# Engine split of the transposed-softmax copies out of PSUM in the two multi-head attention stages

A Trainium2 kernel in raw Bass, reviewed for correctness before it was run.

## The reference

~~~python
import numpy as np
import jax
import jax.numpy as jnp
def _softmax(x, axis=-1):
    return jax.nn.softmax(x, axis=axis)
def _gelu(x):
    return jax.nn.gelu(x, approximate=True)
def _silu(x):
    return jax.nn.silu(x)
def _sigmoid(x):
    return jax.nn.sigmoid(x)
def _layernorm(x, axis=-1, eps=1e-05):
    m = jnp.mean(x, axis=axis, keepdims=True)
    v = jnp.var(x, axis=axis, keepdims=True)
    return (x - m) / jnp.sqrt(v + eps)
def _scatter_add(tgt, idx, src, axis=0):
    return tgt.at[idx].add(src)
def _segment_sum(src, seg, n):
    return jax.ops.segment_sum(src, seg, n)
kernel_name = 'mk_conv_attn_hybrid_d4_conv_nchw512_r4_17d616'
def setup_inputs(seed: int=0):
    np.random.seed(seed)
    _w = jnp.asarray
    def _rec_inputs():
        import jax
        import jax.numpy as jnp
        _gk = jax.random.key(seed)
        x = -0.0003929 + 0.9999 * jax.random.normal(jax.random.fold_in(_gk, 1), (8, 128, 16, 16), jnp.float32)
        return x
    x = _rec_inputs()
    def _L0_conv_setup():
        import jax, jax.numpy as jnp
        import numpy as np
        key = jax.random.key(seed)
        k1, k2, k3, k4, k5 = jax.random.split(key, 5)
        B, C, H, W = (8, 128, 16, 16)
        mid = C // 8
        x = jax.random.normal(k1, (B, C, H, W), dtype=jnp.float32)
        Wb = jax.random.normal(k2, (mid, C), dtype=jnp.float32) * (1.0 / np.sqrt(C))
        Wc = jax.random.normal(k3, (mid, C), dtype=jnp.float32) * (1.0 / np.sqrt(C))
        Wd = jax.random.normal(k4, (C, C), dtype=jnp.float32) * (1.0 / np.sqrt(C))
        gamma = jax.random.normal(k5, (1,), dtype=jnp.float32)
        return {'x': x, 'Wb': Wb, 'Wc': Wc, 'Wd': Wd, 'gamma': gamma}
    _L0_conv_all = _L0_conv_setup()
    _L0_conv_in = {k: v for k, v in _L0_conv_all.items() if k in ('Wb', 'Wc', 'Wd', 'gamma')}
    del _L0_conv_all
    def _L1_conv_setup():
        import jax, jax.numpy as jnp
        import numpy as np
        NUM_HEADS = 8
        key = jax.random.key(seed)
        k1, k2, k3 = jax.random.split(key, 3)
        B, C, H, W = (16, 128, 32, 32)
        x = jax.random.normal(k1, (B, C, H, W), dtype=jnp.float32)
        W_qkv = jax.random.normal(k2, (3 * C, C), dtype=jnp.float32) * (2.0 / (3 * C)) ** 0.5
        b_qkv = jnp.zeros((3 * C,), dtype=jnp.float32)
        W_proj = jax.random.normal(k3, (C, C), dtype=jnp.float32) * (2.0 / C) ** 0.5
        b_proj = jnp.zeros((C,), dtype=jnp.float32)
        return {'x': x, 'W_qkv': W_qkv, 'b_qkv': b_qkv, 'W_proj': W_proj, 'b_proj': b_proj}
    _L1_conv_all = _L1_conv_setup()
    _L1_conv_in = {k: v for k, v in _L1_conv_all.items() if k in ('W_qkv', 'b_qkv', 'W_proj', 'b_proj')}
    del _L1_conv_all
    def _L2_attn_setup():
        import jax, jax.numpy as jnp
        import numpy as np
        key = jax.random.key(seed)
        x = jax.random.normal(key, (4, 1024, 128), dtype=jnp.float32)
        return {'x': x}
    _L2_attn_all = _L2_attn_setup()
    _L2_attn_in = {k: v for k, v in _L2_attn_all.items() if k in ()}
    del _L2_attn_all
    def _L2_ffn_setup():
        import jax, jax.numpy as jnp
        import numpy as np
        K = 2
        key = jax.random.key(seed)
        ks = jax.random.split(key, 6)
        B, T, d, E, dff = (2, 512, 128, 8, 512)
        x = jax.random.normal(ks[0], (B, T, d), dtype=jnp.float32)
        Wg = jax.random.normal(ks[1], (d, E), dtype=jnp.float32) * 0.02
        W1 = jax.random.normal(ks[2], (E, d, dff), dtype=jnp.float32) * 0.02
        b1 = jnp.zeros((E, dff), dtype=jnp.float32)
        W2 = jax.random.normal(ks[3], (E, dff, d), dtype=jnp.float32) * 0.02
        b2 = jnp.zeros((E, d), dtype=jnp.float32)
        return {'x': x, 'Wg': Wg, 'W1': W1, 'b1': b1, 'W2': W2, 'b2': b2}
    _L2_ffn_all = _L2_ffn_setup()
    _L2_ffn_in = {k: v for k, v in _L2_ffn_all.items() if k in ('Wg', 'W1', 'b1', 'W2', 'b2')}
    del _L2_ffn_all
    def _L3_attn_setup():
        import jax, jax.numpy as jnp
        import numpy as np
        B, T, D, H, C, WIN = (2, 512, 128, 8, 16, 32)
        EPS = 1e-06
        def _rms_norm(x, w):
            norm = jax.lax.rsqrt(jnp.mean(x * x, axis=-1, keepdims=True) + EPS)
            return x * norm * w
        def _apply_rope(x, cos_p, sin_p):
            half = x.shape[-1] // 2
            x1, x2 = (x[..., :half], x[..., half:])
            rotated = jnp.concatenate([-x2, x1], axis=-1)
            return x * cos_p + rotated * sin_p
        key = jax.random.key(seed)
        ks = jax.random.split(key, 5)
        h = jax.random.normal(ks[0], (B, T, D), dtype=jnp.float32)
        inv_freq = 1.0 / 10000.0 ** (jnp.arange(0, C, 2, dtype=jnp.float32) / C)
        pos = jnp.arange(T, dtype=jnp.float32)
        freqs = pos[:, None] * inv_freq[None, :]
        emb = jnp.concatenate([freqs, freqs], axis=-1)
        rope_cos = jnp.cos(emb)
        rope_sin = jnp.sin(emb)
        scale = 0.02
        W_q = jax.random.normal(ks[1], (D, H * C), dtype=jnp.float32) * scale
        W_k = jax.random.normal(ks[2], (D, H * C), dtype=jnp.float32) * scale
        W_v = jax.random.normal(ks[3], (D, H * C), dtype=jnp.float32) * scale
        W_o = jax.random.normal(ks[4], (H * C, D), dtype=jnp.float32) * scale
        q_norm_w = jnp.ones((C,), dtype=jnp.float32)
        k_norm_w = jnp.ones((C,), dtype=jnp.float32)
        return {'h': h, 'rope_cos': rope_cos, 'rope_sin': rope_sin, 'W_q': W_q, 'W_k': W_k, 'W_v': W_v, 'W_o': W_o, 'q_norm_w': q_norm_w, 'k_norm_w': k_norm_w}
    _L3_attn_all = _L3_attn_setup()
    _L3_attn_in = {k: v for k, v in _L3_attn_all.items() if k in ('rope_cos', 'rope_sin', 'W_q', 'W_k', 'W_v', 'W_o', 'q_norm_w', 'k_norm_w')}
    del _L3_attn_all
    def _L3_ffn_setup():
        import jax, jax.numpy as jnp
        import numpy as np
        B, T, D = (4, 256, 128)
        E, TOP_K, H = (8, 2, 64)
        key = jax.random.key(seed)
        ks = jax.random.split(key, 8)
        s = 0.02
        return {'x': jax.random.normal(ks[0], (B, T, D), dtype=jnp.float32), 'router': jax.random.normal(ks[1], (D, E), dtype=jnp.float32) * s, 'shared_gate': jax.random.normal(ks[2], (D, H), dtype=jnp.float32) * s, 'shared_up': jax.random.normal(ks[3], (D, H), dtype=jnp.float32) * s, 'shared_down': jax.random.normal(ks[4], (H, D), dtype=jnp.float32) * s, 'W_gate': jax.random.normal(ks[5], (E, D, H), dtype=jnp.float32) * s, 'W_up': jax.random.normal(ks[6], (E, D, H), dtype=jnp.float32) * s, 'W_down': jax.random.normal(ks[7], (E, H, D), dtype=jnp.float32) * s}
    _L3_ffn_all = _L3_ffn_setup()
    _L3_ffn_in = {k: v for k, v in _L3_ffn_all.items() if k in ('router', 'shared_gate', 'shared_up', 'shared_down', 'W_gate', 'W_up', 'W_down')}
    del _L3_ffn_all
    return {'x': x, 'L0_conv_Wb': _L0_conv_in['Wb'], 'L0_conv_Wc': _L0_conv_in['Wc'], 'L0_conv_Wd': _L0_conv_in['Wd'], 'L0_conv_gamma': _L0_conv_in['gamma'], 'L1_conv_W_qkv': _L1_conv_in['W_qkv'], 'L1_conv_b_qkv': _L1_conv_in['b_qkv'], 'L1_conv_W_proj': _L1_conv_in['W_proj'], 'L1_conv_b_proj': _L1_conv_in['b_proj'], 'L2_ffn_Wg': _L2_ffn_in['Wg'], 'L2_ffn_W1': _L2_ffn_in['W1'], 'L2_ffn_b1': _L2_ffn_in['b1'], 'L2_ffn_W2': _L2_ffn_in['W2'], 'L2_ffn_b2': _L2_ffn_in['b2'], 'L3_attn_rope_cos': _L3_attn_in['rope_cos'], 'L3_attn_rope_sin': _L3_attn_in['rope_sin'], 'L3_attn_W_q': _L3_attn_in['W_q'], 'L3_attn_W_k': _L3_attn_in['W_k'], 'L3_attn_W_v': _L3_attn_in['W_v'], 'L3_attn_W_o': _L3_attn_in['W_o'], 'L3_attn_q_norm_w': _L3_attn_in['q_norm_w'], 'L3_attn_k_norm_w': _L3_attn_in['k_norm_w'], 'L3_ffn_router': _L3_ffn_in['router'], 'L3_ffn_shared_gate': _L3_ffn_in['shared_gate'], 'L3_ffn_shared_up': _L3_ffn_in['shared_up'], 'L3_ffn_shared_down': _L3_ffn_in['shared_down'], 'L3_ffn_W_gate': _L3_ffn_in['W_gate'], 'L3_ffn_W_up': _L3_ffn_in['W_up'], 'L3_ffn_W_down': _L3_ffn_in['W_down']}
def reference(x, L0_conv_Wb, L0_conv_Wc, L0_conv_Wd, L0_conv_gamma, L1_conv_W_qkv, L1_conv_b_qkv, L1_conv_W_proj, L1_conv_b_proj, L2_ffn_Wg, L2_ffn_W1, L2_ffn_b1, L2_ffn_W2, L2_ffn_b2, L3_attn_rope_cos, L3_attn_rope_sin, L3_attn_W_q, L3_attn_W_k, L3_attn_W_v, L3_attn_W_o, L3_attn_q_norm_w, L3_attn_k_norm_w, L3_ffn_router, L3_ffn_shared_gate, L3_ffn_shared_up, L3_ffn_shared_down, L3_ffn_W_gate, L3_ffn_W_up, L3_ffn_W_down):
    import jax
    import jax.numpy as jnp
    def _L0_conv_ref(x, Wb, Wc, Wd, gamma):
        import jax, jax.numpy as jnp
        import numpy as np
        B, C, H, W = x.shape
        N = H * W
        xf = x.reshape(B, C, N)
        b = jnp.einsum('mc,bcn->bnm', Wb, xf)
        c = jnp.einsum('mc,bcn->bmn', Wc, xf)
        d = jnp.einsum('oc,bcn->bno', Wd, xf)
        attn = jax.nn.softmax(jnp.einsum('bnm,bmk->bnk', b, c), axis=-1)
        out = jnp.einsum('bnk,bko->bno', attn, d)
        out = out.transpose(0, 2, 1).reshape(B, C, H, W)
        return gamma * out + x
    def _L1_conv_ref(x, W_qkv, b_qkv, W_proj, b_proj):
        import jax, jax.numpy as jnp
        import numpy as np
        NUM_HEADS = 8
        B, C, H, W = x.shape
        N = H * W
        heads = NUM_HEADS
        head_dim = C // heads
        scale = head_dim ** (-0.5)
        qkv = jnp.einsum('bchw,oc->bohw', x, W_qkv) + b_qkv[None, :, None, None]
        qkv = qkv.reshape(B, 3, heads, head_dim, N)
        q, k, v = (qkv[:, 0], qkv[:, 1], qkv[:, 2])
        q = jnp.swapaxes(q, -1, -2)
        v = jnp.swapaxes(v, -1, -2)
        attn = jnp.einsum('bhnd,bhdm->bhnm', q, k) * scale
        attn = jax.nn.softmax(attn, axis=-1)
        out = jnp.einsum('bhnm,bhmd->bhnd', attn, v)
        out = jnp.swapaxes(out, -1, -2)
        out = out.reshape(B, C, H, W)
        out = jnp.einsum('bchw,oc->bohw', out, W_proj) + b_proj[None, :, None, None]
        return out
    def _L2_attn_ref(x):
        import jax, jax.numpy as jnp
        import numpy as np
        raw_weights = jnp.einsum('btk,bsk->bts', x, x)
        weights = jax.nn.softmax(raw_weights, axis=2)
        y = jnp.einsum('bts,bsk->btk', weights, x)
        return y
    def _L2_ffn_ref(x, Wg, W1, b1, W2, b2):
        import jax, jax.numpy as jnp
        import numpy as np
        K = 2
        logits = jnp.einsum('btd,de->bte', x, Wg)
        probs = jax.nn.softmax(logits, axis=-1)
        top_p, _top_i = jax.lax.top_k(probs, K)
        top_p = top_p / jnp.sum(top_p, axis=-1, keepdims=True)
        b2_sum = jnp.sum(b2, axis=0)
        out = jnp.zeros_like(x)
        for i in range(K):
            w_in = x * top_p[..., i:i + 1]
            h = jax.nn.gelu(jnp.einsum('btd,edf->ebtf', w_in, W1) + b1[:, None, None, :], approximate=False)
            out = out + jnp.einsum('ebtf,efd->btd', h, W2) + b2_sum
        return out
    def _L3_attn_ref(h, rope_cos, rope_sin, W_q, W_k, W_v, W_o, q_norm_w, k_norm_w):
        import jax, jax.numpy as jnp
        import numpy as np
        B, T, D, H, C, WIN = (2, 512, 128, 8, 16, 32)
        EPS = 1e-06
        def _rms_norm(x, w):
            norm = jax.lax.rsqrt(jnp.mean(x * x, axis=-1, keepdims=True) + EPS)
            return x * norm * w
        def _apply_rope(x, cos_p, sin_p):
            half = x.shape[-1] // 2
            x1, x2 = (x[..., :half], x[..., half:])
            rotated = jnp.concatenate([-x2, x1], axis=-1)
            return x * cos_p + rotated * sin_p
        Bx, Tx, _ = h.shape
        q = (h @ W_q).reshape(Bx, Tx, H, C)
        k = (h @ W_k).reshape(Bx, Tx, H, C)
        v = (h @ W_v).reshape(Bx, Tx, H, C)
        q = _rms_norm(q, q_norm_w)
        k = _rms_norm(k, k_norm_w)
        positions = jnp.arange(Tx)
        cos_p = rope_cos[positions]
        sin_p = rope_sin[positions]
        q = _apply_rope(q.transpose(0, 2, 1, 3), cos_p, sin_p).transpose(0, 2, 1, 3)
        k = _apply_rope(k.transpose(0, 2, 1, 3), cos_p, sin_p).transpose(0, 2, 1, 3)
        i = positions[:, None]
        j = positions[None, :]
        sw_mask = (j <= i) & (j > i - WIN)
        logits = jnp.einsum('bthc,bshc->bhts', q, k) / np.sqrt(C).astype(np.float32)
        logits = jnp.where(sw_mask[None, None], logits, jnp.float32(-jnp.inf))
        attn = jax.nn.softmax(logits, axis=-1)
        out = jnp.einsum('bhts,bshc->bthc', attn, v).reshape(Bx, Tx, H * C)
        return out @ W_o
    def _L3_ffn_ref(x, router, shared_gate, shared_up, shared_down, W_gate, W_up, W_down):
        import jax, jax.numpy as jnp
        import numpy as np
        B, T, D = (4, 256, 128)
        E, TOP_K, H = (8, 2, 64)
        b, t, d = x.shape
        n = b * t
        x_flat = x.reshape(n, d)
        shared_out = jax.nn.silu(x_flat @ shared_gate) * (x_flat @ shared_up) @ shared_down
        probs = jax.nn.softmax(x_flat @ router, axis=-1)
        topk_scores, topk_idx = jax.lax.top_k(probs, TOP_K)
        combine = jnp.zeros((n, E), dtype=x.dtype)
        combine = combine.at[jnp.arange(n)[:, None], topk_idx].set(topk_scores)
        gate = jax.nn.silu(jnp.einsum('nd,edh->enh', x_flat, W_gate))
        up = jnp.einsum('nd,edh->enh', x_flat, W_up)
        y = jnp.einsum('enh,ehd->end', gate * up, W_down)
        routed_out = jnp.einsum('ne,end->nd', combine, y)
        return (shared_out + routed_out).reshape(b, t, d)
    def _gn(v, G=32, eps=1e-05):
        B_, C_, H_, W_ = v.shape
        g = v.reshape(B_, G, C_ // G, H_, W_)
        m = jnp.mean(g, axis=(2, 3, 4), keepdims=True)
        s = jnp.var(g, axis=(2, 3, 4), keepdims=True)
        return ((g - m) / jnp.sqrt(s + eps)).reshape(v.shape)
    def _ln_c(v, eps=1e-06):
        m = jnp.mean(v, axis=1, keepdims=True)
        s = jnp.var(v, axis=1, keepdims=True)
        return (v - m) / jnp.sqrt(s + eps)
    def _ln_t(v, eps=1e-05):
        m = jnp.mean(v, axis=-1, keepdims=True)
        s = jnp.var(v, axis=-1, keepdims=True)
        return (v - m) / jnp.sqrt(s + eps)
    def _to_tokens(v):
        B_, C_, H_, W_ = v.shape
        return v.reshape(B_, C_, H_ * W_).transpose(0, 2, 1)
    def _from_tokens(t, like):
        B_, C_, H_, W_ = like.shape
        return t.transpose(0, 2, 1).reshape(B_, C_, H_, W_)
    x = _L0_conv_ref(x, L0_conv_Wb, L0_conv_Wc, L0_conv_Wd, L0_conv_gamma)
    x = x + _L1_conv_ref(_gn(x), L1_conv_W_qkv, L1_conv_b_qkv, L1_conv_W_proj, L1_conv_b_proj)
    t = _to_tokens(x)
    t = t + _L2_attn_ref(_ln_t(t))
    t = t + _L2_ffn_ref(_ln_t(t), L2_ffn_Wg, L2_ffn_W1, L2_ffn_b1, L2_ffn_W2, L2_ffn_b2)
    t = t + _L3_attn_ref(_ln_t(t), L3_attn_rope_cos, L3_attn_rope_sin, L3_attn_W_q, L3_attn_W_k, L3_attn_W_v, L3_attn_W_o, L3_attn_q_norm_w, L3_attn_k_norm_w)
    t = t + _L3_ffn_ref(_ln_t(t), L3_ffn_router, L3_ffn_shared_gate, L3_ffn_shared_up, L3_ffn_shared_down, L3_ffn_W_gate, L3_ffn_W_up, L3_ffn_W_down)
    x = _from_tokens(t, x)
    return x
_drawn_inputs = setup_inputs
def setup_inputs(seed=0):
    import zlib
    import numpy as np
    out = dict(_drawn_inputs(seed))
    spreads = {'L1_conv_b_qkv': (0.0, 0.1),
     'L1_conv_b_proj': (0.0, 0.1),
     'L2_ffn_b1': (0.0, 0.1),
     'L2_ffn_b2': (0.0, 0.1),
     'L3_attn_q_norm_w': (1.0, 0.6),
     'L3_attn_k_norm_w': (1.0, 0.6)}
    factors = {'L2_ffn_Wg': 8.0,
     'L3_attn_rope_cos': 8.0,
     'L3_attn_rope_sin': 8.0,
     'L3_attn_W_q': 8.0,
     'L3_attn_W_k': 8.0,
     'L3_attn_W_v': 5.496,
     'L3_attn_W_o': 5.565,
     'L3_ffn_router': 8.0,
     'L3_ffn_shared_gate': 8.0,
     'L3_ffn_shared_up': 8.0,
     'L3_ffn_shared_down': 8.0,
     'L3_ffn_W_gate': 8.0,
     'L3_ffn_W_up': 8.0,
     'L3_ffn_W_down': 8.0}
    for name, (base, spread) in spreads.items():
        noise = np.random.default_rng([zlib.crc32(name.encode()), seed]).standard_normal(out[name].shape)
        drawn = base * np.exp(spread * noise) if base else spread * noise
        out[name] = jnp.asarray(drawn.astype(out[name].dtype))
    for name, factor in factors.items():
        out[name] = (out[name] * factor).astype(out[name].dtype)
    return out
~~~

## The kernel before

This version passed the check below.

Parts that the change does not touch are left out, as marked.

~~~python
from contextlib import ExitStack
import concourse.bass as bass
from concourse import mybir
from concourse.alu_op_type import AluOpType as ALU
F32 = mybir.dt.float32
BF16 = mybir.dt.bfloat16
I32 = mybir.dt.int32
U32 = mybir.dt.uint32
ACT = mybir.ActivationFunctionType
AX = mybir.AxisListType
P = 128
IMAGES = 8
N = 256
TOKENS = IMAGES * N
GROUPS = 4
W = TOKENS // GROUPS
TILES = W // P
PAIR = W // N
NT = N // P
HEADS, HD = 8, 16
SLOTS = 4
EXPERTS = 8
FF = 512
FT = EXPERTS * FF // P
EH = 64
WIN = 32
KEYS = WIN + P
NO_KEY = -1.0e30
# ... lines 29 to 48 left out
def kernel_body(nc, A, out):
    with ExitStack() as ctx:
        def sb(name, shape, dt=F32):
            return ctx.enter_context(nc.sbuf_tensor(name, shape, dt))
        def sem(name):
            return ctx.enter_context(nc.semaphore(name))
        def signal(name, per, ahead=False):
            return Signal(sem(name), per, ahead)
        bank = [ctx.enter_context(nc.psum_tensor(f"bank{k}", [P, 512], F32)) for k in range(8)]
        R = sb("R", [P, TOKENS])
        XN_C = sb("XN_C", [P, TOKENS])
        XN_T = sb("XN_T", [P, TOKENS])
        R_C = sb("R_C", [P, TOKENS])
# ... lines 62 to 130 left out
        X = A["x"].rearrange("b c h w -> c b (h w)")
        OUT = out.rearrange("b c h w -> c b (h w)")
# ... lines 133 to 146 left out
        RSQRT, RSQRT_POOL = 10, 13
# ... lines 148 to 162 left out
        NORM = 3 + RSQRT
# ... lines 164 to 167 left out
        with nc.Block() as block:
# ... lines 169 to 245 left out
            def _(dve):
# ... lines 247 to 270 left out
                H = HD // 2
# ... lines 272 to 285 left out
        with nc.Block() as block:
# ... lines 287 to 315 left out
                        pe.wait_ge(s_E.sem, s_E.after(i, 2 * b + 2))
                        for t in range(NT):
                            for kt in range(NT):
                                ins = nc.tensor.transpose(bank[6 + b][:, kt * N + t * P:kt * N + (t + 1) * P],
                                                          E_s[:, b, t, kt * P:(kt + 1) * P], ident[:, :])
                        ins.then_inc(s_ET.sem, 1)
                    pe.wait_ge(a_st.sem, a_st.after(i, 4))
                    for b in range(PAIR):
                        pe.wait_ge(s_ETs.sem, s_ETs.after(i, b + 1))
                        for t in range(NT):
                            for kt in range(NT):
                                ins = nc.tensor.matmul(bank[b][:, t * P:(t + 1) * P],
                                                       ET_s[:, b, kt, t * P:(t + 1) * P], v_s[:, b * NT + kt, :],
                                                       start=(kt == 0), stop=(kt == NT - 1))
                        ins.then_inc(s_O.sem, 1)
                    pe.wait_ge(s_r.sem, s_r.after(i))
                    for t in range(TILES):
                        ins = nc.tensor.transpose(bank[2][:, t * P:(t + 1) * P], r_s[:, t * P:(t + 1) * P], ident[:, :])
                    ins.then_inc(s_rc.sem, 1)
                    pe.wait_ge(s_mm.sem, s_mm.after(i))
                    nc.tensor.matmul(bank[3][:, 0:2 * PAIR], groups4[:, :], mm_s[:, :, :].rearrange("p b m -> p (b m)"),
                                     start=True, stop=True).then_inc(s_gm.sem, 1)
            @block.scalar
            def _(act):
                with act.Fori(0, GROUPS) as i:
                    act.wait_ge(ps_x.sem, ps_x.after(i))
                    act.wait_ge(s_done.sem, s_done.before(i))
                    nc.scalar.copy(xT_s[:, :], bank[0][:, :]).then_inc(a_st.sem, 1)
                    act.wait_ge(ps_q.sem, ps_q.after(i, 1))
                    nc.scalar.copy(q_s[:, :], bank[1][0:16, :]).then_inc(a_st.sem, 1)
                    act.wait_ge(ps_q.sem, ps_q.after(i, 2))
                    nc.scalar.copy(k_s[:, :], bank[2][0:16, :]).then_inc(a_st.sem, 1)
                    act.wait_ge(ps_d.sem, ps_d.after(i))
                    nc.scalar.copy(v_s[:, :, :].rearrange("p t c -> p (t c)"), bank[3][:, :]).then_inc(a_st.sem, 1)
                    for b in range(PAIR):
                        act.wait_ge(s_nm.sem, s_nm.after(i, b + 1))
                        for t in range(NT):
                            nc.scalar.activation(E_s[:, b, t, 0:N], bank[4 + b][:, t * N:(t + 1) * N], ACT.Exp,
                                                 bias=negmax[:, b, 0, t:t + 1],
                                                 accum_out=rowsum[:, b, 0, t:t + 1]).then_inc(s_E.sem, 1)
            @block.vector
            def _(dve):
                link = Chain(dve, s_link)
                STEPS = 9 + RSQRT
                dve.sem_inc(s_done.sem, s_done.ahead)
                with dve.Fori(0, GROUPS) as i:
                    link.turn(i, STEPS)
                    for b in range(PAIR):
                        dve.wait_ge(s_S.sem, s_S.after(i, b + 1))
                        nc.vector.tensor_reduce(negmax[:, b, 0, :], bank[4 + b][:, :].rearrange("p (t k) -> p t k", t=NT),
                                                AX.X, ALU.max, negate=True).then_inc(s_nm.sem, 1)
                    for b in range(PAIR):
                        dve.wait_ge(s_ET.sem, s_ET.after(i, b + 1))
                        nc.vector.tensor_copy(ET_s[:, b, :, :].rearrange("p k n -> p (k n)"), bank[6 + b][:, :]).then_inc(s_ETs.sem, 1)
                    dve.wait_ge(s_E.sem, s_E.after(i))
                    link(nc.vector.reciprocal(rinv[:, :, 0, :], rowsum[:, :, 0, :]))
                    link(nc.vector.tensor_scalar(rinv[:, :, 0, :], rinv[:, :, 0, :], gamma_all[:, :], None, ALU.mult))
                    for b in range(PAIR):
                        dve.wait_ge(s_O.sem, s_O.after(i, b + 1))
                        for t in range(NT):
                            a = (b * NT + t) * P
                            ins = nc.vector.scalar_tensor_tensor(r_s[:, a:a + P], bank[b][:, t * P:(t + 1) * P],
                                                                 rinv[:, b, 0, t:t + 1], xT_s[:, a:a + P], ALU.mult, ALU.add)
                    ins.then_inc(s_r.sem, 1)
                    dve.wait_ge(s_r.sem, s_r.after(i))
                    link(nc.vector.tensor_tensor(R[:, bass.ds(i * W, W)].rearrange("p (t c) -> p t c", c=P),
                                                 r_s[:, :].rearrange("p (t c) -> p t c", c=P),
                                                 bp_all[:, None, :].broadcast_to([P, TILES, P]), ALU.add))
                    dve.wait_ge(s_rc.sem, s_rc.after(i))
                    for b in range(PAIR):
                        ins = nc.vector.bn_stats(stats[:, b, :], bank[2][:, b * N:(b + 1) * N])
                    link(ins)
                    hold(dve)
                    for b in range(PAIR):
                        ins = nc.vector.bn_aggr(mm_s[:, b, :], stats[:, b, :])
                    link(ins)
                    link(nc.vector.tensor_tensor(ntmp[:, 0:PAIR], mm_s[:, :, 0], mm_s[:, :, 0], ALU.mult))
                    nc.vector.tensor_tensor(mm_s[:, :, 1], mm_s[:, :, 1], ntmp[:, 0:PAIR], ALU.add).then_inc(s_mm.sem, 1)
                    dve.wait_ge(s_gm.sem, s_gm.after(i))
                    link(nc.vector.tensor_copy(gm[:, :, :].rearrange("p b m -> p (b m)"), bank[3][:, 0:2 * PAIR]))
                    link(nc.vector.tensor_tensor(ntmp[:, 0:PAIR], gm[:, :, 0], gm[:, :, 0], ALU.mult))
                    link(nc.vector.scalar_tensor_tensor(var[:, 0:PAIR], gm[:, :, 1], 1e-5, ntmp[:, 0:PAIR],
                                                        ALU.add, ALU.subtract))
                    rsqrt(nc.vector, link, 0, PAIR)
                    for b in range(PAIR):
                        ins = nc.vector.tensor_scalar(XN_C[:, bass.ds(i * W + b * N, N)], bank[2][:, b * N:(b + 1) * N],
                                                      gm[:, b, 0:1], rstd[:, b:b + 1], ALU.subtract, ALU.mult)
                    ins.then_inc(s_done.sem, 1)
                    link.ended(STEPS)
        PARTS = 3
        BLOCKS_Q = (0, 0, 0, 1, 1, 1, 2, 2)
        BLOCKS_K = (0, 1, 2, 0, 1, 2, 0, 1)
        STACK_DMAS = len(BLOCKS_Q) + 3
        qk_dram = nc.dram_tensor("qk_parts", (IMAGES, 2, PARTS, P, N), BF16, kind="Internal").ap()
        vall = ctx.enter_context(nc.sbuf_tensor("vall", [P, TOKENS], F32))
        v_pad = ctx.enter_context(nc.sbuf_tensor("v_pad", [P, PAIR, NT, HEADS, 32], F32))
        stack = ctx.enter_context(nc.sbuf_tensor("stack", [P, PAIR, 2, HEADS, N], BF16))
        prep1 = ctx.enter_context(ExitStack())
        xs2 = prep1.enter_context(nc.sbuf_tensor("xs2", [P, 2, W], F32))
        qk_f = prep1.enter_context(nc.sbuf_tensor("qk_f", [P, 2, 2, W], F32))
        parts = prep1.enter_context(nc.sbuf_tensor("parts", [P, 2, PARTS, 2, W], BF16))
        def write_parts(sp, parts, g, b, part, done):
            for kind in range(2):
                sp.dma_start(qk_dram[bass.ds(g * PAIR, PAIR), kind, part, :, :].rearrange("b p n -> p b n"),
                             parts[:, b, part, kind, :].rearrange("p (b n) -> p b n", n=N)).then_inc(done.sem, 16)
        def read_stack(sp, image, b, done):
            rows = [qk_dram[image, kind, :, :, :].rearrange("o a (d h) n -> (o a d) (h n)", h=HEADS) for kind in range(2)]
            for n, part in enumerate(BLOCKS_Q):
                sp.dma_start(stack[n * HD:(n + 1) * HD, b, 0, :, :].rearrange("p h n -> p (h n)"),
                             rows[0][part * HD:(part + 1) * HD, :]).then_inc(done.sem, 16)
            for n, count in ((0, 3), (3, 3), (6, 2)):
                sp.dma_start(stack[n * HD:(n + count) * HD, b, 1, :, :].rearrange("p h n -> p (h n)"),
                             rows[1][0:count * HD, :]).then_inc(done.sem, 16)
        xs_in = [signal(f"l1_xs_in{b}", 16) for b in range(2)]
        p_q, p_v, a_qk, v_st = signal("l1_qk", 2 * 2), signal("l1_v", 2, True), signal("l1_qk_stored", 2, True), signal("l1_v_stored", 2, True)
        s_c1, s_r1, s_c2, s_c3 = (signal("l1_part1", 2), signal("l1_rest1", 2), signal("l1_part2", 2),
                                  signal("l1_part3", 2, True))
        s_out = [signal(f"l1_parts_in_dram{b}", 6 * 16, True) for b in range(2)]
        s_vpad = sem("v_pads_set")
        qk_in = [signal(f"l1_stack_in{b}", STACK_DMAS * 16) for b in range(PAIR)]
        with nc.Block() as block:
            @block.sync
            def _(sp):
                for b in range(2):
                    sp.sem_inc(s_out[b].sem, s_out[b].ahead)
                for i in range(GROUPS // 2):
                    for b in range(2):
                        sp.wait_ge(p_v.sem, p_v.after(i, b - 1))
                        sp.dma_start(xs2[:, b, :], XN_C[:, bass.ds((i * 2 + b) * W, W)]).then_inc(xs_in[b].sem, 16)
                    if i == 1:
                        sp.wait_ge(s_out[0].sem, s_out[0].after(0))
                        read_stack(sp, bass.ds(0, 1), 0, qk_in[0])
                    for b in range(2):
                        sp.wait_ge(s_c1.sem, s_c1.after(i, b + 1))
                        write_parts(sp, parts, i * 2 + b, b, 0, s_out[b])
                        sp.wait_ge(s_c2.sem, s_c2.after(i, b + 1))
                        write_parts(sp, parts, i * 2 + b, b, 1, s_out[b])
                        sp.wait_ge(s_c3.sem, s_c3.after(i, b + 1))
                        write_parts(sp, parts, i * 2 + b, b, 2, s_out[b])
                for b in range(2):
                    sp.wait_ge(s_out[b].sem, s_out[b].after(GROUPS // 2 - 1))
            @block.tensor
            def _(pe):
                pe.sem_inc(p_v.sem, p_v.ahead)
                with pe.Fori(0, GROUPS // 2) as i:
                    for b in range(2):
                        pe.wait_ge(xs_in[b].sem, xs_in[b].after(i))
                        pe.wait_ge(a_qk.sem, a_qk.after(i, b - 1))
                        for kind in range(2):
                            nc.tensor.matmul(bank[3 * b + kind][:, :], Wqk1[:, kind, :], xs2[:, b, :],
                                             start=True, stop=True).then_inc(p_q.sem, 1)
                        pe.wait_ge(v_st.sem, v_st.after(i, b - 1))
                        for t in range(TILES):
                            ins = nc.tensor.matmul(bank[3 * b + 2][:, t * P:(t + 1) * P], xs2[:, b, t * P:(t + 1) * P],
                                                   WvT[:, :], start=True, stop=True)
                        ins.then_inc(p_v.sem, 1)
            @block.scalar
            def _(act):
                act.sem_inc(a_qk.sem, a_qk.ahead)
                with act.Fori(0, GROUPS // 2) as i:
                    for b in range(2):
                        act.wait_ge(s_c3.sem, s_c3.after(i, b - 1))
                        for kind in range(2):
                            act.wait_ge(p_q.sem, p_q.after(i, 2 * b + kind + 1))
                            ins = nc.scalar.activation(qk_f[:, b, kind, :], bank[3 * b + kind][:, :], ACT.Identity,
                                                       bias=bqk[:, kind:kind + 1], scale=HD ** -0.5 if kind == 0 else 1.0)
                        ins.then_inc(a_qk.sem, 1)
                        act.wait_ge(s_out[b].sem, s_out[b].before(i))
                        act.wait_ge(a_qk.sem, a_qk.after(i, b + 1))
                        nc.scalar.copy(parts[:, b, 0, :, :], qk_f[:, b, :, :]).then_inc(s_c1.sem, 1)
                    for b in range(2):
                        act.wait_ge(s_r1.sem, s_r1.after(i, b + 1))
                        nc.scalar.copy(parts[:, b, 1, :, :], qk_f[:, b, :, :]).then_inc(s_c2.sem, 1)
            @block.vector
            def _(dve):
                dve.sem_inc(s_c3.sem, s_c3.ahead)
                dve.sem_inc(v_st.sem, v_st.ahead)
                with dve.Fori(0, GROUPS // 2) as i:
                    for b in range(2):
                        dve.wait_ge(p_v.sem, p_v.after(i, b + 1))
                        nc.vector.tensor_tensor(vall[:, bass.ds((i * 2 + b) * W, W)].rearrange("p (t c) -> p t c", c=P),
                                                bank[3 * b + 2][:, :].rearrange("p (t c) -> p t c", c=P),
                                                bv_all[:, None, :].broadcast_to([P, TILES, P]), ALU.add).then_inc(v_st.sem, 1)
                        dve.wait_ge(s_c1.sem, s_c1.after(i, b + 1))
                        nc.vector.tensor_tensor(qk_f[:, b, :, :], qk_f[:, b, :, :], parts[:, b, 0, :, :], ALU.subtract).then_inc(s_r1.sem, 1)
                    for b in range(2):
                        dve.wait_ge(s_c2.sem, s_c2.after(i, b + 1))
                        nc.vector.tensor_tensor(parts[:, b, 2, :, :], qk_f[:, b, :, :], parts[:, b, 1, :, :], ALU.subtract).then_inc(s_c3.sem, 1)
            @block.gpsimd
            def _(pool):
                nc.gpsimd.memset(v_pad[:, :, :, :, :], 0.0).then_inc(s_vpad, 1)
                pool.wait_ge(s_vpad, 1)
        prep1.close()
        UNITS = PAIR * HEADS
        ET_LAG, PV_LAG = 3, 4
        ON_ACT = 4
        def exists(i, n):
            return n >= 0 or not (isinstance(i, int) and i == 0)
        INVERT, STORE, SPREAD, SCALE, PROJECT, ADD, NORMALISE, TURN, KEEP = 2, 4, 6, 7, 0, 1, 5, 5, 6
        def all_turns(eng, steps):
            for s in range(UNITS):
                steps(0, s, True)
            with eng.Fori(1, GROUPS) as i:
                for s in range(UNITS):
                    steps(i, s, True)
            for s in range(HEADS + KEEP + 1):
                steps(GROUPS, s, False)
        def attention(name, windowed, Wp, qk_in):
            s_v = signal(name + "_v_padded", PAIR)
            s_S, s_nm, s_E = signal(name + "_scores", UNITS, True), signal(name + "_negmax", UNITS), signal(name + "_exp", UNITS)
            s_ET, s_PV = signal(name + "_ET", UNITS), signal(name + "_PV", UNITS, True)
            s_ETs, s_ETa = signal(name + "_ET_stored", UNITS - UNITS // ON_ACT), signal(name + "_ET_stored_act", UNITS // ON_ACT)
            s_o, s_rx, s_rT, s_oT, s_y = (signal(name + "_o", PAIR), signal(name + "_rinv_spread", PAIR), signal(name + "_rinvT", PAIR),
                                          signal(name + "_oT", PAIR), signal(name + "_y", PAIR))
            s_ri, s_mv, s_rs = signal(name + "_rinv", PAIR), signal(name + "_moments", PAIR), signal(name + "_rstd", PAIR)
            s_xn, s_xT, s_kept, s_done = (signal(name + "_xn", PAIR), signal(name + "_xnT", PAIR), signal(name + "_xn_kept", PAIR, True),
                                          signal(name + "_done", PAIR))
            s_link, s_link_p = sem(name + "_steps"), sem(name + "_pool_steps")
            def stored(u):
                return (s_ETa, u // ON_ACT + 1) if u % ON_ACT == ON_ACT - 1 else (s_ETs, u + 1 - (u + 1) // ON_ACT)
            width = 2 * (KEYS if windowed else N)
            turned = 3 * P if windowed else 2 * N
            Ew = E_s[:, :, :, :].rearrange("p j t n -> p j (t n)")[:, :, 0:P + KEYS]
            with nc.Block() as block:
                @block.sync
                def _(sp):
                    read_stack(sp, bass.ds(1, 1), 1, qk_in[1])
                    with sp.Fori(1, GROUPS) as i:
                        for b in range(PAIR):
                            sp.wait_ge(s_S.sem, s_S.after(i, (b - 1) * HEADS))
                            read_stack(sp, bass.ds(i * PAIR + b, 1), b, qk_in[b])
                @block.tensor
                def _(pe):
                    pe.sem_inc(s_S.sem, s_S.ahead)
                    pe.sem_inc(s_PV.sem, s_PV.ahead)
                    def scores(i, u):
                        b, h, j = u // HEADS % PAIR, u % HEADS, u % SLOTS
                        if h == 0:
                            pe.wait_ge(qk_in[b].sem, qk_in[b].after(i))
                        if exists(i, u - SLOTS):
                            pe.wait_ge(s_E.sem, s_E.after(i, u - SLOTS + 1))
                        q, k = stack[:, b, 0, h, :], stack[:, b, 1, h, :]
                        if windowed:
                            nc.tensor.matmul(bank[j][:, 0:2 * KEYS], identb[:, :], bandb[:, :, :].rearrange("p t s -> p (t s)"),
                                             start=True, stop=False, skip_group_check=True)
                            nc.tensor.matmul(bank[j][:, WIN:KEYS], q[:, 0:P], k[:, 0:P],
                                             start=False, stop=False, skip_group_check=True)
                            nc.tensor.matmul(bank[j][:, KEYS:2 * KEYS], q[:, P:N], k[:, P - WIN:N],
                                             start=False, stop=True, skip_group_check=True).then_inc(s_S.sem, 1)
                        else:
                            for t in range(NT):
                                ins = nc.tensor.matmul(bank[j][:, t * N:(t + 1) * N], q[:, t * P:(t + 1) * P], k,
                                                       start=True, stop=True)
                            ins.then_inc(s_S.sem, 1)
                    def turn_exp(i, u):
                        pe.wait_ge(s_E.sem, s_E.after(i, u + 1))
                        if exists(i, u - 2):
                            of, count = stored(u - 2)
                            pe.wait_ge(of.sem, of.after(i, count))
                        if windowed:
                            for n, a in enumerate((0, P + WIN, WIN)):
                                ins = nc.tensor.transpose(bank[4 + u % 2][:, n * P:(n + 1) * P],
                                                          Ew[:, u % SLOTS, a:a + P], ident[:, :])
                        else:
                            for t in range(NT):
                                for kt in range(NT):
                                    ins = nc.tensor.transpose(bank[4 + u % 2][:, kt * N + t * P:kt * N + (t + 1) * P],
                                                              E_s[:, u % SLOTS, t, kt * P:(kt + 1) * P], ident[:, :])
                        ins.then_inc(s_ET.sem, 1)
                    def values(i, u):
                        image, b, h = u // HEADS, u // HEADS % PAIR, u % HEADS
                        of, count = stored(u)
                        pe.wait_ge(of.sem, of.after(i, count))
                        if h == 0:
                            pe.wait_ge(s_v.sem, s_v.after(i, image + 1))
                            if exists(i, image - 1):
                                pe.wait_ge(s_o.sem, s_o.after(i, image))
                        rows, at = slice(32 * (h % SLOTS), 32 * (h % SLOTS) + 32), h // SLOTS * N
                        if windowed:
                            for t in range(NT):
                                nc.tensor.matmul(bank[6][rows, at + t * P:at + (t + 1) * P], v_pad[:, b, t, h, :],
                                                 ET_s[:, u % SLOTS, 0, t * P:(t + 1) * P], start=True, stop=(t == 0),
                                                 skip_group_check=True)
                            nc.tensor.matmul(bank[6][rows, at + P:at + N], v_pad[P - WIN:P, b, 0, h, :],
                                             ET_s[P - WIN:P, u % SLOTS, 1, 0:P], start=False, stop=True,
                                             skip_group_check=True).then_inc(s_PV.sem, 1)
                        else:
                            for kt in range(NT):
                                ins = nc.tensor.matmul(bank[6][rows, at:at + N], v_pad[:, b, kt, h, :],
                                                       ET_s[:, u % SLOTS, kt, :], start=(kt == 0), stop=(kt == NT - 1))
                            ins.then_inc(s_PV.sem, 1)
                    def steps(i, s, new):
                        r, image = s % HEADS, s // HEADS - 1
                        if new:
                            scores(i, s)
                        if exists(i, s - ET_LAG) and (new or s < ET_LAG):
                            turn_exp(i, s - ET_LAG)
                        if exists(i, s - PV_LAG) and (new or s < PV_LAG):
                            values(i, s - PV_LAG)
                        if r == SPREAD and exists(i, image) and (new or image < 0):
                            pe.wait_ge(s_rx.sem, s_rx.after(i, image + 1))
                            if exists(i, image - 1):
                                pe.wait_ge(s_done.sem, s_done.after(i, image))
                            for half in range(2):
                                for t in range(NT):
                                    ins = nc.tensor.transpose(bank[7][:, half * N + t * P:half * N + (t + 1) * P],
                                                              rx[:, t, half, :], ident[:, :])
                            ins.then_inc(s_rT.sem, 1)
                        if r == PROJECT and exists(i, image - 1):
                            pe.wait_ge(s_oT.sem, s_oT.after(i, image))
                            for t in range(NT):
                                for half in range(2):
                                    ins = nc.tensor.matmul(bank[7][:, t * P:(t + 1) * P], oT[:, half, t * P:(t + 1) * P],
                                                           Wp[:, half, :], start=(half == 0), stop=(half == 1))
                            ins.then_inc(s_y.sem, 1)
                        if r == TURN and exists(i, image - 1):
                            pe.wait_ge(s_xn.sem, s_xn.after(i, image))
                            for t in range(NT):
                                a = (image - 1) % PAIR * N + t * P
                                ins = nc.tensor.transpose(bank[7][:, N + t * P:N + (t + 1) * P], xn_s[:, a:a + P], ident[:, :])
                            ins.then_inc(s_xT.sem, 1)
                    all_turns(pe, steps)
                @block.scalar
                def _(act):
                    def steps(i, s, new):
                        r, image = s % HEADS, s // HEADS - 1
                        if r == NORMALISE and exists(i, image - 1):
                            b = (image - 1) % PAIR
                            act.wait_ge(s_rs.sem, s_rs.after(i, image))
                            for t in range(b * NT, (b + 1) * NT):
                                ins = nc.scalar.activation(xn_s[:, t * P:(t + 1) * P], r_s[:, t * P:(t + 1) * P], ACT.Identity,
                                                           bias=shift[:, t:t + 1], scale=rstd[:, t:t + 1])
                            ins.then_inc(s_xn.sem, 1)
                        if r == KEEP and exists(i, image - 1):
                            act.wait_ge(s_xT.sem, s_xT.after(i, image))
                            hold(act)
                            nc.scalar.copy(XN_C[:, bass.ds(i * W + (image - 1) * N, N)], bank[7][:, N:2 * N]).then_inc(s_done.sem, 1)
                        if r == STORE and exists(i, image) and (new or image < 0):
                            if exists(i, image - 1):
                                act.wait_ge(s_oT.sem, s_oT.after(i, image))
                            act.wait_ge(s_PV.sem, s_PV.after(i, (image + 1) * HEADS))
                            nc.scalar.copy(o_raw[:, :, :].rearrange("p f n -> p (f n)"), bank[6][:, :]).then_inc(s_o.sem, 1)
                        if new:
                            act.wait_ge(s_nm.sem, s_nm.after(i, s + 1))
                            if exists(i, s - SLOTS):
                                act.wait_ge(s_ET.sem, s_ET.after(i, s - SLOTS + 1))
                            for t in range(NT):
                                if windowed:
                                    to, of = (Ew[:, s % SLOTS, 0:P], bank[s % SLOTS][:, WIN:KEYS]) if t == 0 else (
                                        Ew[:, s % SLOTS, P:P + KEYS], bank[s % SLOTS][:, KEYS:2 * KEYS])
                                else:
                                    to, of = E_s[:, s % SLOTS, t, :], bank[s % SLOTS][:, t * N:(t + 1) * N]
                                ins = nc.scalar.activation(to, of,
                                                           ACT.Exp, bias=negmax[:, s // HEADS, s % HEADS, t:t + 1],
                                                           accum_out=rowsum[:, s // HEADS, s % HEADS, t:t + 1])
                            ins.then_inc(s_E.sem, 1)
                        u = s - ET_LAG
                        if exists(i, u) and (new or u < 0) and u % ON_ACT == ON_ACT - 1:
                            act.wait_ge(s_ET.sem, s_ET.after(i, u + 1))
                            if exists(i, u - SLOTS):
                                act.wait_ge(s_PV.sem, s_PV.after(i, u - SLOTS + 1))
                            nc.scalar.copy(ET_s[:, u % SLOTS, :, :].rearrange("p k n -> p (k n)")[:, 0:turned],
                                           bank[4 + u % 2][:, 0:turned]).then_inc(s_ETa.sem, 1)
                    all_turns(act, steps)
                @block.vector
                def _(dve):
                    link = Chain(dve, s_link)
                    STEPS = 3
                    def steps(i, s, new):
                        r, image = s % HEADS, s // HEADS - 1
                        if new:
                            dve.wait_ge(s_S.sem, s_S.after(i, s + 1))
                            nc.vector.tensor_reduce(negmax[:, s // HEADS, s % HEADS, :],
                                                    bank[s % SLOTS][:, 0:width].rearrange("p (t k) -> p t k", t=NT),
                                                    AX.X, ALU.max, negate=True).then_inc(s_nm.sem, 1)
                        u = s - ET_LAG
                        if exists(i, u) and (new or u < 0) and u % ON_ACT != ON_ACT - 1:
                            dve.wait_ge(s_ET.sem, s_ET.after(i, u + 1))
                            if exists(i, u - SLOTS):
                                dve.wait_ge(s_PV.sem, s_PV.after(i, u - SLOTS + 1))
                            nc.vector.tensor_copy(ET_s[:, u % SLOTS, :, :].rearrange("p k n -> p (k n)")[:, 0:turned],
                                                  bank[4 + u % 2][:, 0:turned]).then_inc(s_ETs.sem, 1)
                        if r == INVERT and exists(i, image) and (new or image < 0):
                            if exists(i, image - 1):
                                dve.wait_ge(s_rx.sem, s_rx.after(i, image))
                            dve.wait_ge(s_E.sem, s_E.after(i, (image + 1) * HEADS))
                            nc.vector.reciprocal(rinv[:, image % PAIR, :, :], rowsum[:, image % PAIR, :, :]).then_inc(s_ri.sem, 1)
                        if r == SCALE and exists(i, image) and (new or image < 0):
                            dve.wait_ge(s_rT.sem, s_rT.after(i, image + 1))
                            dve.wait_ge(s_o.sem, s_o.after(i, image + 1))
                            nc.vector.tensor_tensor(oT[:, :, :].rearrange("p f n -> p (f n)"), o_raw[:, :, :].rearrange("p f n -> p (f n)"),
# ... lines 707 to 783 left out
        def sb2(name, shape, dt=F32):
            return layer2.enter_context(nc.sbuf_tensor(name, shape, dt))
        PB = sb2("PB", [P, GROUPS * 2 * W])
# ... lines 787 to 796 left out
        with nc.Block() as block:
# ... lines 798 to 864 left out
            def _(dve):
                link = Chain(dve, s_link)
                STEPS = 3 + NORM + 3
# ... lines 868 to 910 left out
        D_LAG, RING = 3, 3
        with nc.Block() as block:
# ... lines 913 to 937 left out
            def _(dve):
                link = Chain(dve, s_link)
                STEPS = 2 + NORM
# ... lines 941 to 982 left out
        def sb3(name, shape, dt=F32):
            return prep3.enter_context(nc.sbuf_tensor(name, shape, dt))
# ... lines 985 to 1000 left out
        with nc.Block() as block:
# ... lines 1002 to 1064 left out
            def _(dve):
                link = Chain(dve, s_link)
                STEPS = 3 + RSQRT
# ... lines 1068 to 1101 left out
            def _(pool):
                H = HD // 2
# ... lines 1104 to 1115 left out
        ALL = TOKENS // P
# ... lines 1117 to 1181 left out
        BLOCKS = 5
# ... lines 1183 to 1250 left out
_INS = ["x", "L0_conv_Wb", "L0_conv_Wc", "L0_conv_Wd", "L0_conv_gamma", "L1_conv_W_qkv", "L1_conv_b_qkv",
# ... lines 1252 to 1255 left out
def kernel(**inputs):
# ... lines 1257 to 1262 left out
    for name in _INS:
        a = _np.ascontiguousarray(inputs[name])
        arrays[f"in_{name}_dram"] = a
        args[name] = nc.dram_tensor(f"in_{name}_dram", a.shape, _mybir.dt.from_np(a.dtype), kind="ExternalInput").ap()
    out = nc.dram_tensor("out_0_dram", (8, 128, 16, 16), _mybir.dt.float32, kind="ExternalOutput").ap()
# ... lines 1268 to 1271 left out
~~~

## The change

Each attention unit's exponentials are transposed into bank 4 or 5 and then copied to `ET_s`. Until now Scalar took every fourth copy and Vector took the others, with one semaphore per engine. Raising `ON_ACT` well above the 16 units of a group gives these copies to Vector, so that Scalar keeps its time for the exponentials and the normalisation. The shares of `s_ETs` and `s_ETa` and the lookup `stored(u)` all derive from `ON_ACT`, so one constant moves the work.

~~~diff
--- before.py
+++ after.py
@@ -507,9 +507,9 @@
                 pool.wait_ge(s_vpad, 1)
         prep1.close()
         UNITS = PAIR * HEADS
         ET_LAG, PV_LAG = 3, 4
-        ON_ACT = 4
+        ON_ACT = 1024
         def exists(i, n):
             return n >= 0 or not (isinstance(i, int) and i == 0)
         INVERT, STORE, SPREAD, SCALE, PROJECT, ADD, NORMALISE, TURN, KEEP = 2, 4, 6, 7, 0, 1, 5, 5, 6
         def all_turns(eng, steps):
~~~

## The check

The check is the build for the chip, then a run in the instruction-level simulator with its race detector on. The run must end, and the outputs must be finite and agree with the reference within bounds. The ways it can end:

A. it passes
B. a data race: two accesses to the same memory (SBUF, PSUM or DRAM) that nothing orders, a PSUM bank conflict among them
C. a semaphore race: a wait that different increments can meet, or an increment or clear that is not ordered with a wait and can change what the wait sees
D. deadlock or hang: instructions wait on each other for ever, whether the build finds the cycle, the simulator stops, or the run times out
E. NaN or inf turns up in an output or on the way
F. wrong values: finite, but they differ from the reference by more than the check allows
G. a read of memory that was never written or still holds another tile's data, or an access out of bounds
H. the build refuses the kernel: no space, an operand or instruction that the hardware rules do not allow, or a check of the builder such as low-precision accumulation
I. the chip stops the program with an error

## The review, before the run

`TOKENS` is 2048, `W` is 512, `PAIR` is 2 and `UNITS` is 16. `ON_ACT` fixes four things: the per-trip counts of `s_ETs` and `s_ETa`, `stored(u)`, and the two tests that decide which engine copies unit u. `Signal` is not shown. The old numbers fit `after(i, n)` = i·per + n, plus the lead where there is one.

**Who copies each unit.** The copy at step s handles `u = s - ET_LAG`, so u runs from -3 to 12. Units 13, 14 and 15 are always seen as -3, -2 and -1 of the next trip or of the drain. Python's `-1 % 1024` is 1023, which equals `ON_ACT - 1`. Scalar therefore still copies unit 15 of every group, and Vector skips it through `u % ON_ACT != ON_ACT - 1`. Vector makes 15 copies per group and Scalar makes 1.

**What the signals assume.** `UNITS - UNITS // ON_ACT` is 16 for `s_ETs`, and `UNITS // ON_ACT` is 0 for `s_ETa`. Both are off by one from the real increments. The old value was consistent because 4 divides 16: 12 and 4, with -1 and 15 in the same class.

**Trip 0.** Only u ≥ 0 exists. `stored(u)` gives `s_ETs` counts 1 to 13, and Vector makes 13 increments for units 0 to 12. Bank 4/5 reuse is held by `stored(u - 2)`. Reuse of an `ET_s` slot is held by `s_PV.after(i, u - SLOTS + 1)`. This trip is safe, including units 3, 7 and 11, which have moved to Vector.

**Trip 1, on the Tensor queue.**
- s=0: `turn_exp(-3)` needs `stored(-5)`, which is 16 - 3 = 13 and is met. `values(-4)` needs 14, which Vector's copy of -3 supplies.
- s=1: `turn_exp(-2)` needs 14. `values(-3)` needs 15, which Vector's copy of -2 supplies.
- s=2: `turn_exp(-1)` needs 15 and runs, bringing `s_ET` to 16. `values(-2)` has count -1 - (-1) = 0, so it waits for `s_ETs` ≥ 16.

`s_ETs` stands at 13 + 2 = 15. Vector skips u=-1 at s=2, so the sixteenth increment is its copy of u=0 at s=3. Before that copy Vector waits for `s_S.after(i, s + 1)`, and then for `s_ET` to reach 17. Both come from Tensor's step 3, `scores(1, 3)` and `turn_exp(1, 0)`, which sit behind the blocked `values(-2)`. Scalar can finish its copy of -1, but that raises only `s_ETa`; it then waits at step 3 for a `negmax` from Vector. No other engine increments `s_ETs`, so the cycle is closed in the first (L1) call of `attention`.

**Behind it.** `stored(-1)` returns `(s_ETa, 0)` with a per-trip count of 0, so `values(-1)` and `turn_exp(1)` would wait for zero. That would let Tensor read `ET_s` slot 3 before Scalar writes it, and overwrite bank 5 during Scalar's read. These are real races, but they belong to steps 3 and 4 of trip 1, after the stall.

**Found safe.**
- Before the stall each `s_ETs` wait is at or above the copy it needs, so no read is early.
- `s_ETs` is raised by Vector alone and `s_ETa` by Scalar alone.
- `s_E`, `s_nm`, `s_PV`, `s_o` and `s_rx` do not depend on `ON_ACT`.
- Shapes, dtypes, SBUF use and numerics are unchanged.

The remaining doubt is whether the builder accepts a wait whose value is a loop register times zero.

Least trust: `stored(u)` together with the per-trip count of `s_ETs`, at negative u.

A 2%, B 4%, C 2%, D 87%, E 0%, F 1%, G 1%, H 3%, I 0%.

Forecast: D

## The result

The version deadlocked.

~~~text
DeadlockException: Deadlock detected!
simulate(): machine quiescent with 18 timeline(s) still parked — deadlock:
  core 0 I-1029: parked on DeviceAcquire { device: Engine { engine: PE, component: WAIT_STAGE }, role: OTHER, parts: DeviceParts { mask: 65535, mode: 0 } }
  core 0 I-1029: parked on SemWait { wait: SyncWait { sync_type: semaphore, id: 150, ant_name: Some("l1_ET_stored"), wait_mode: sem_ge_reg, wait_value: None, wait_reg: Some("PE_tmp_978") }, receive_overhead_ns: 29 }
  core 0 I-1030: parked on DeviceAcquire { device: Engine { engine: PE, component: WAIT_STAGE }, role: OTHER, parts: DeviceParts { mask: 65535, mode: 0 } }
  core 0 I-1032: parked on DeviceAcquire { device: Engine { engine: PE, component: WAIT_STAGE }, role: OTHER, parts: DeviceParts { mask: 65535, mode: 0 } }
  core 0 I-1033: parked on DeviceAcquire { device: Engine { engine: PE, component: WAIT_STAGE }, role: OTHER, parts: DeviceParts { mask: 65535, mode: 0 } }
  core 0 I-1035: parked on DeviceAcquire { device: Engine { engine: PE, component: WAIT_STAGE }, role: OTHER, parts: DeviceParts { mask: 65535, mode: 0 } }
  core 0 I-1402: parked on SemWait { wait: SyncWait { sync_type: semaphore, id: 146, ant_name: Some("l1_negmax"), wait_mode: sem_ge_reg, wait_value: None, wait_reg: Some("Activation_tmp_1399") }, receive_overhead_ns: 4 }
  core 0 I-1680: parked on SemWait { wait: SyncWait { sync_type: semaphore, id: 145, ant_name: Some("l1_scores"), wait_mode: sem_ge_reg, wait_value: None, wait_reg: Some("DVE_tmp_1677") }, receive_overhead_ns: 7 }
  core 0 I-1682: parked on DeviceAcquire { device: Engine { engine: DVE, component: WAIT_STAGE }, role: OTHER, parts: DeviceParts { mask: 65535, mode: 0 } }
  core 0 I-1992: parked on SemWait { wait: SyncWait { sync_type: semaphore, id: 160, ant_name: Some("l1_xn"), wait_mode: sem_ge_reg, wait_value: None, wait_reg: Some("Pool_tmp_1903") }, receive_overhead_ns: 8 }
  core 0 I-5862: parked on SemWait { wait: SyncWait { sync_type: semaphore, id: 145, ant_name: Some("l1_scores"), wait_mode: sem_ge_reg, wait_value: None, wait_reg: Some("SP_tmp_732") }, receive_overhead_ns: 0 }
  Core 0: PE waits for DVE, DVE waits for PE.
  The program has branches, so an instruction said to be still to come may never run.
  Core 0: PE is stuck at I-1029 (Matmult, kernel.py:604): l1_ET_stored (Sem150) is 15 and must be >= 16. DVE I-1624 (TensorCopy, kernel.py:696) adds 1 on each pass of its loop, and DVE is stuck in that loop at I-1680; 16 more instructions would add to it.
[cut]
~~~

## The repair

A later version passed the same check. Against the failing version:

~~~diff
--- before.py
+++ after.py
@@ -502,19 +502,19 @@
                         dve.wait_ge(s_c2.sem, s_c2.after(i, b + 1))
                         nc.vector.tensor_tensor(parts[:, b, 2, :, :], qk_f[:, b, :, :], parts[:, b, 1, :, :], ALU.subtract).then_inc(s_c3.sem, 1)
             @block.gpsimd
             def _(pool):
                 nc.gpsimd.memset(v_pad[:, :, :, :, :], 0.0).then_inc(s_vpad, 1)
                 pool.wait_ge(s_vpad, 1)
         prep1.close()
         UNITS = PAIR * HEADS
         ET_LAG, PV_LAG = 3, 4
-        ON_ACT = 1024
+        ON_ACT = 8
         def exists(i, n):
             return n >= 0 or not (isinstance(i, int) and i == 0)
         INVERT, STORE, SPREAD, SCALE, PROJECT, ADD, NORMALISE, TURN, KEEP = 2, 4, 6, 7, 0, 1, 5, 5, 6
         def all_turns(eng, steps):
             for s in range(UNITS):
                 steps(0, s, True)
             with eng.Fori(1, GROUPS) as i:
                 for s in range(UNITS):
                     steps(i, s, True)
~~~

## Why

**The fault.** `ON_ACT = 1024` makes three expressions disagree. They agree where `ON_ACT` divides `UNITS` (16), as 4 did; 1024 does not divide it, and here they disagree.
- The counts per trip: `UNITS - UNITS // ON_ACT` is 16 for `s_ETs`, and `UNITS // ON_ACT` is 0 for `s_ETa`.
- The engine tests: `u % ON_ACT != ON_ACT - 1` for Vector, and the same with `==` for Scalar. The last unit of a group is copied in the next trip, or in the drain, as u = -1. `-1 % 1024` is 1023, so Scalar still takes it. Vector makes 15 copies per group, not 16.
- `stored(u)` at negative u, whose count starts from the per-trip totals.

**The sequence.** `after(i, n)` lies in the part left out. i·per + n fits the tool's numbers. In trip 0 Vector copies units 0 to 12 and raises `s_ETs` to 13. In trip 1 it copies u = -3 and u = -2, which makes 15. At s = 2 it skips u = -1.

Tensor's step 2 of trip 1 issues `scores(i, 2)`, then `turn_exp(i, -1)`, then `values(i, -2)`. The count from `stored(-2)` is -1 - (-1) = 0, so `values` waits for `s_ETs` ≥ 16.

The sixteenth increment is Vector's copy of u = 0 in its step 3. In that step the reduction comes first, with `dve.wait_ge(s_S.sem, s_S.after(i, s + 1))`. The increment it needs comes from `scores(i, 3)`, which follows `values(i, -2)` in Tensor's order. So Tensor waits for Vector's copy, and Vector waits for Tensor's next scores.

**The message.** The tool says "l1_ET_stored (Sem150) is 15 and must be >= 16" at kernel.py:604. Counted from the diff header, that is the matmul of the branch without a window in `values`. Line 696 is Vector's `tensor_copy` into `ET_s`, and Vector is parked on `l1_scores`. Scalar, parked on `l1_negmax`, and SP, parked on `l1_scores`, are held downstream. Pool waits on `l1_xn`; its code is left out. The "16 more instructions" besides I-1624 fit 15 copies in the loop body and 2 in the drain.

**The repair.** `ON_ACT = 8` is its only changed line, and it is a cure. 8 divides 16 and `-1 % 8` is 7, so Scalar takes units 7 and 15, 2 per group, and Vector takes 14. Trip 0 gives `s_ETs` 12 increments, and u = -3 and u = -2 bring it to 14. `values(i, -2)` in trip 1 now waits for 14 + 0. Unit -1 maps to `(s_ETa, 0)`, which is 2 in trip 1: one increment from unit 7 and one from unit -1.

The repair does not give Vector every copy. That would need the engine tests and `stored` to have a case without Scalar (not run).

**Not settled.** With a count of 0 per trip for `s_ETa`, `values(i, -1)` and `turn_exp(i, 1)` would have waited for zero and so been unordered against Scalar's copy. The run stopped before them, so those races are derived from the code and not shown.

## On a chip

Yes: the semaphore would be one short and Tensor and Vector would wait on each other for ever, which follows from the code's own counts. The Trainium skill's page "Debugging Trainium Hangs" names unsatisfiable semaphore waits as a usual cause of kernel hangs; no chip run is shown.

## The review in hindsight

The forecast was right, with the exact values. The deciding step was to take the lag seriously and evaluate the split at negative u: "Python's `-1 % 1024` is 1023, which equals `ON_ACT - 1`. Scalar therefore still copies unit 15 of every group". From there it compared 15 real increments with the 16 the signal assumes. It then walked the first loop trip wait by wait until one came out a count short: "`s_ETs` stands at 13 + 2 = 15."

It also checked that the missing increment was queued behind the blocked engine, through `scores(1, 3)`, before it called this a deadlock and not a delay. The tool's 15 against 16, the parked `l1_scores` wait of Vector and the parked `l1_negmax` wait of Scalar all match the trace.

It put the unordered accesses behind the stall, which is why D and not B came first. Its open doubt, whether the builder accepts a wait of a loop register times zero, was answered by the simulator being reached. The form of `after` was inferred and said to be so.

## What to carry to other kernels

When one constant sets both how work is split between engines and how many increments each semaphore expects, count the real increments of each engine over one full trip and compare them with the declared count. If the loop is pipelined with a lag, evaluate the modulo and floor-division expressions at the negative indices too, because in Python `-1 % n` is `n - 1` for every positive integer n. A divisor that does not divide the group, or is larger than it, is the value to try first.
